# A change to a kernel

A Trainium2 kernel in raw Bass. Each change is traced through the code before it is run; then its result is given, and at the end why.

## The inputs

From the reference program:

~~~python
kernel_name = 'mk_decoder_postln_d1_seqx_r8_3276b5'
~~~

The reference program's inputs, by name, type and shape:

~~~text
x: float32 [8, 128, 128]
ctx_1024: float32 [8, 77, 128]
L0_attn_w_qkv: float32 [128, 384]
L0_attn_b_qkv: float32 [384]
L0_attn_w_out: float32 [128, 128]
L0_attn_b_out: float32 [128]
L0_xattn_Wq: float32 [128, 128]
L0_xattn_bq: float32 [128]
L0_xattn_Wk: float32 [128, 128]
L0_xattn_bk: float32 [128]
L0_xattn_Wv: float32 [128, 128]
L0_xattn_bv: float32 [128]
L0_xattn_Wo: float32 [128, 128]
L0_xattn_bo: float32 [128]
L0_ffn_gate_w: float32 [128, 8]
L0_ffn_w1: float32 [8, 128, 512]
L0_ffn_b1: float32 [8, 512]
L0_ffn_w2: float32 [8, 512, 128]
L0_ffn_b2: float32 [8, 128]
~~~

## The kernel

This version passes the check below. Parts that the changes do not touch are left out, as marked.

~~~python
from contextlib import ExitStack
import concourse.bass as bass
from concourse import mybir
F32 = mybir.dt.float32
I32 = mybir.dt.int32
U32 = mybir.dt.uint32
BF16 = mybir.dt.bfloat16
ACT = mybir.ActivationFunctionType
ALU = mybir.AluOpType
AX = mybir.AxisListType
P = 128
B, S, D = 8, 128, 128
H, HD = 16, 8
G, J = 4, 4
Q = 32
NQ = S // Q
W = 16
SK = 77
BAND = 32
E, FF = 8, 512
FC = FF // P
EPS = 1e-5
MASKED = -1e30
NB = B * S // P + E - 1
GATE, TOKEN = D, D + 1
RW = D + 2
NO_TOKEN = B * S
CAPACITY = B * S
SLOTS = E * CAPACITY + (E - 1) * P
PACK = 8
class Chain:
    pass
def build(nc, t, out, slots):
    with ExitStack() as ctx:
        def sb(name, shape, dt=F32):
            return ctx.enter_context(nc.sbuf_tensor(name, shape, dt))
        def sem(name):
            return ctx.enter_context(nc.semaphore(name))
        ps = ctx.enter_context(nc.psum_tensor("ps", [P, 8, 512], F32))
        bank = lambda i: ps[:, i, :]
        BACK, FEAT, AV, OUT = 4, 5, 6, 7
        PLACE, SPARE = 0, 2
        UNITS = 2 * B
# ... lines 44 to 63 left out
        before = sb("before", [P, P], BF16)
# ... lines 65 to 70 left out
        neg_half = sb("neg_half", [P, 4])
# ... lines 72 to 110 left out
        qx = sb("qx", [P, B, NQ, J, Q])
# ... lines 112 to 124 left out
        stats = sb("stats", [S, B, 6])
        mv = sb("mv", [S, B, 2])
        var_eps = sb("var_eps", [S, B])
        rstd = sb("rstd", [S, B])
        def attention(name, n_keys, scale, masked, at):
            c = Chain()
            c.n_keys, c.scale, c.masked, c.at = n_keys, scale, masked, at
# ... lines 132 to 189 left out
        self_.key_blocks = (1, 2, 0, 3)
        cross.sums = tuple((i, 3, NQ, 0) for i in range(3))
        cross.key_blocks = (0, 1, 2)
        self_.loads_v, cross.loads_v = ((0, 32), (1, 32), (2, 32), (3, 32)), ((0, 32), (1, 32), (2, SK - 64))
        s_x = [sem(f"s_x{half}") for half in range(2)]
        s_context = sem("s_context")
        s_context_t_ps = sem("s_context_t_ps")
        s_context_t = sem("s_context_t")
        shifted = sb("shifted", [P, B, E])
        exps = sb("exps", [P, B, E])
        ranked = sb("ranked", [P, B, E])
        top = sb("top", [P, B])
        top_rank = sb("top_rank", [P, B])
        sum_exps = sb("sum_exps", [P, B])
        rank = sb("rank", [P, E])
        rank_i = sb("rank_i", [P, E], I32)
        chosen = sb("chosen", [P, 2 * B, E], BF16)
        place = sb("place", [P, B, E])
        slot_f = sb("slot_f", [P, B])
        slot_of = sb("slot_of", [P, B], U32)
        reaches = sb("reaches", [1, E, B])
        n_blocks = sb("n_blocks", [1, E])
        gaps = sb("gaps", [1, E])
        below = sb("below", [1, E, E])
        end_block = sb("end_block", [1, E])
        ended = sb("ended", [1, 16, E])
        skipped = sb("skipped", [1, 16, E])
        n_skipped = sb("n_skipped", [1, 16])
        first_row = sb("first_row", [1, 16], I32)
        n_ended = sb("n_ended", [1, 16])
        digits = sb("digits", [1, 2, PACK])
        packs_f = sb("packs_f", [1, 2])
        packs = sb("packs", [1, 2], I32)
        vx_flat = vx[:].rearrange("p b c j w g -> p (b c j w g)")
        w1_all = vx_flat[:, 0:E * FF].rearrange("p (e f) -> p e f", e=E)
        w2_all = sb("w2_all", [P, E, FC, D])
        qx_flat = qx[:].rearrange("p b a j y -> p (b a j y)")
        xin = qx_flat[:, 0:NB * RW].rearrange("p (j r) -> p j r", j=NB)
        normed = qx_flat[:, NB * RW:NB * (RW + D)].rearrange("p (j r) -> p j r", j=NB)
        xin_t = av_all[:].rearrange("p b u s -> p (b u s)")[:, 0:NB * P].rearrange("p (j r) -> p j r", j=NB)
        hid = pt[:].rearrange("p n k -> p (n k)")[:, 0:2 * FC * P].rearrange("p (a c n) -> p a c n", a=2, c=FC)
        pad = sb("pad", [P, PACK, RW])
        gated = sb("gated", [P, 2, D])
        s_chosen = sem("s_chosen")
        s_rank_i = sem("s_rank_i")
        s_rank = sem("s_rank")
        s_logits_ps = sem("s_logits_ps")
        BATCHES = ((0, 4), (4, 6), (6, 8))
        s_top = sem("s_top")
        s_shifted = sem("s_shifted")
        s_ranked = sem("s_ranked")
        s_top_rank = sem("s_top_rank")
        s_exps = sem("s_exps")
        s_sums = sem("s_sums")
        s_token = sem("s_token")
        s_place_ps = sem("s_place_ps")
        s_placed = sem("s_placed")
        s_mine = sem("s_mine")
        s_slot_f = sem("s_slot_f")
        s_routed = sem("s_routed")
        s_reaches = sem("s_reaches")
        s_n_blocks = sem("s_n_blocks")
        s_gaps = sem("s_gaps")
        s_below = sem("s_below")
        s_end_block = sem("s_end_block")
        s_ended = sem("s_ended")
        s_skipped = sem("s_skipped")
        s_n_skipped = sem("s_n_skipped")
        s_first_row = sem("s_first_row")
        s_n_ended = sem("s_n_ended")
        s_digits = sem("s_digits")
        s_packs_f = sem("s_packs_f")
        s_packs = sem("s_packs")
        s_w1_all = sem("s_w1_all")
        s_w2_all = sem("s_w2_all")
        s_sorted = [sem(f"s_sorted{i}") for i in range(len(BATCHES))]
        s_xin_t_ps = sem("s_xin_t_ps")
        s_cur = sem("s_cur")
        s_up_ps = sem("s_up_ps")
        s_hid = sem("s_hid")
        s_down_ps = sem("s_down_ps")
        s_plus_b2 = sem("s_plus_b2")
        s_gated = sem("s_gated")
        s_fin_stats = sem("s_fin_stats")
        s_fin_mv = sem("s_fin_mv")
        s_fin_var = sem("s_fin_var")
        s_fin_rstd = sem("s_fin_rstd")
        s_fin = sem("s_fin")
        s_out = sem("s_out")
        s_xin = [sem(f"s_xin{j}") for j in range(NB)]
        s_xin_t = sem("s_xin_t")
        ROWS = B // 2
        CH = 2
        NCH = B // CH
        def spread_head(c, queue, half, j, s):
            for i, n in c.loads_v:
                queue.dma_start(vx[Q * j:Q * j + n, halves(half), i, j, :, :],
                                v_sb[Q * i:Q * i + n, halves(half), j, :, :]).then_inc(s, 16)
        halves = lambda half: slice(ROWS * half, ROWS * half + ROWS)
        pair = lambda n: 2 * (n % 2)
        of_pair = lambda k: slice(CH * k, CH * k + CH)
        PAIRS = 2 * NCH
        def expert(packed, j):
            return (packed[j // PACK] // E ** (j % PACK)) % E
        block = ctx.enter_context(nc.Block())
        @block.sync
        def _(sp):
            for half in range(2):
                sp.dma_start(x0[:, halves(half), :], t["x"][halves(half)].rearrange("b s d -> s b d")).then_inc(s_x[half], 16)
            b_qkv = t["L0_attn_b_qkv"]
            col = lambda v: v.rearrange("(p a) -> p a", a=1)
            row = lambda v: v.rearrange("(a d) -> a d", a=1).broadcast_to([P, D])
            for i, v in ((0, b_qkv[0:D]), (1, b_qkv[D:2 * D]), (4, b_qkv[2 * D:])):
                sp.dma_start(bias_cols[:, i:i + 1], col(v)).then_inc(s_small, 16)
            sp.dma_start(bias_rows[:, 0, :], row(t["L0_attn_b_out"])).then_inc(s_small, 16)
            sp.dma_start(w_out[:], t["L0_attn_w_out"]).then_inc(s_small, 16)
            sp.dma_start(context[:], t["ctx_1024"].rearrange("b s d -> s b d")).then_inc(s_context, 16)
            for i, n in enumerate(("Wq", "Wk", "Wv", "Wo")):
                sp.dma_start(w_cross[:, i, :], t["L0_xattn_" + n]).then_inc(s_w_cross, 16)
            for i, v in ((2, t["L0_xattn_bq"]), (3, t["L0_xattn_bk"]), (5, t["L0_xattn_bv"])):
                sp.dma_start(bias_cols[:, i:i + 1], col(v)).then_inc(s_w_late, 16)
            sp.dma_start(bias_rows[:, 1, :], row(t["L0_xattn_bo"])).then_inc(s_w_late, 16)
            sp.dma_start(b1_rows[:], t["L0_ffn_b1"].rearrange("e (c p) -> (e c) p", p=P)).then_inc(s_w_late, 16)
            sp.dma_start(gate_w[:], t["L0_ffn_gate_w"]).then_inc(s_w_late, 16)
            def spread_values(c, half, heads):
                sp.wait_ge(c.s_v_sb, half + 1)
                if not c.masked:
                    sp.wait_ge(s_av_ps, (half + 1) * B)
                for j in heads:
                    spread_head(c, sp, half, j, c.s_vx[half])
            sp.wait_ge(s_vx_zero, 2)
            spread_values(self_, 0, range(J - 1))
            spread_values(self_, 1, range(J))
            sp.dma_start(b2_all[:].rearrange("p e d -> p (e d)"),
                         t["L0_ffn_b2"].rearrange("(a e) d -> a (e d)", a=1).broadcast_to([P, E * D])).then_inc(s_b2_all, 16)
            def load_w2(first, after):
                sp.wait_ge(s_av_ps, after)
                sp.dma_start(w2_all[:, first:first + 2], t["L0_ffn_w2"][first:first + 2].rearrange("e (c p) d -> p e c d", p=P)).then_inc(s_w2_all, 16)
            load_w2(0, 4)
            load_w2(2, 6)
            spread_values(cross, 0, range(J))
            load_w2(4, 11)
            load_w2(6, 13)
            spread_values(cross, 1, range(J))
            sp.wait_ge(s_pad, 2)
            parts = slots.rearrange("(p n) r -> p (n r)", p=P)
            pads = pad[:].rearrange("p a r -> p (a r)")
            for first in range(0, SLOTS // P, PACK):
                end = min(first + PACK, SLOTS // P)
                sp.wait_ge(s_av_ps, UNITS + 2 + first // PACK)
                sp.dma_start(parts[:, first * RW:end * RW], pads[:, 0:(end - first) * RW]).then_inc(s_prefilled, 16)
            sp.wait_ge(s_av_ps, 2 * UNITS)
            sp.dma_start(w1_all, t["L0_ffn_w1"].rearrange("e d f -> d e f")).then_inc(s_w1_all, 16)
            sp.wait_ge(s_first_row, 1)
            row_of_block = lambda j: sp.value_load(first_row[0:1, j:j + 1], min_val=0, max_val=SLOTS - P)
            ahead = [row_of_block(j) for j in range(3)]
            for s_batch, (first, end) in zip(s_sorted, BATCHES):
                sp.wait_ge(s_batch, 16 * (end - first))
            for j in range(NB):
                row = ahead[j] if j < len(ahead) else row_of_block(j)
                sp.dma_start(xin[:, j, :], slots[bass.ds(row, P), :]).then_inc(s_xin[j], 16)
        @block.gpsimd
        def _(pool):
            g = nc.gpsimd
            g.memset(ones[:], 1.0).then_inc(s_ones, 1)
            g.iota(row_i[:], pattern=[[1, Q]], base=0, channel_multiplier=0).then_inc(s_iota, 1)
            pool.wait_ge(s_ones, 1)
            g.affine_select(out=ident[:], in_=ones[:], compare_op=ALU.is_equal, fill=0.0, base=0,
                            pattern=[[-1, P]], channel_multiplier=1).then_inc(s_ident, 1)
            for a, (at, _, n) in enumerate(self_.windows):
                last = g.iota(rel_i[:, at:at + n], pattern=[[1, n]], base=-Q if a else 0, channel_multiplier=0)
            last.then_inc(s_iota, 1)
            pool.wait_ge(s_iota, 2)
            g.tensor_copy(row_f[:], row_i[:]).then_inc(s_const, 1)
            g.tensor_copy(rel[:], rel_i[:]).then_inc(s_const, 1)
            g.memset(vx_flat[:, 0:4096], 0.0).then_inc(s_vx_zero, 1)
            g.memset(ones_bf[:], 1.0).then_inc(s_sort_half, 1)
            g.memset(wide[:], 1.0).then_inc(s_wide, 1)
            g.memset(neg_half[:], -0.5).then_inc(s_neg_half, 1)
            g.iota(rank_i[:], pattern=[[-1, E]], base=E, channel_multiplier=0).then_inc(s_rank_i, 1)
            g.iota(x2_rows[:, :, TOKEN:RW].bitcast(I32), pattern=[[S, B], [0, 1]], base=0, channel_multiplier=1).then_inc(s_token, 1)
            g.memset(pad[:, :, 0:TOKEN], 0.0).then_inc(s_pad, 1)
            g.iota(pad[:, :, TOKEN:RW].bitcast(I32), pattern=[[0, PACK], [0, 1]], base=NO_TOKEN, channel_multiplier=0).then_inc(s_pad, 1)
            g.memset(prob_x[:], 0.0).then_inc(s_pads, 1)
            g.iota(sizes_i[:], pattern=[[P, B]], base=0, channel_multiplier=0).then_inc(s_sort_half, 1)
# ... lines 375 to 380 left out
            last.then_inc(s_bases, 1)
            pool.wait_ge(s_rank_i, 1)
            g.tensor_copy(rank[:], rank_i[:]).then_inc(s_rank, 1)
            pool.wait_ge(s_same_row, 1)
            g.tensor_copy(twice_bf[:].rearrange("p (h y) -> p h y", h=2), same_row[:].unsqueeze(1).broadcast_to([P, 2, Q])).then_inc(s_twice_bf, 1)
            pool.wait_ge(s_sort_half, 4)
            g.affine_select(out=before[:], in_=ones_bf[:], compare_op=ALU.is_ge, fill=0.0, base=-1,
                            pattern=[[1, P]], channel_multiplier=-1).then_inc(s_sort, 1)
            g.tensor_copy(sizes[:], sizes_i[:]).then_inc(s_sort, 1)
            g.tensor_copy(blocks[:], blocks_i[:]).then_inc(s_sort, 1)
            g.affine_select(out=up_to[:], in_=up_to[:], compare_op=ALU.is_ge, fill=0.0, base=0,
                            pattern=[[1, E], [-1, E]], channel_multiplier=0).then_inc(s_sort, 1)
            pool.wait_ge(s_bases, 3)
            g.tensor_copy(bases[:], bases_i[:]).then_inc(s_sort, 1)
            g.tensor_copy(starts[:], starts_i[:]).then_inc(s_sort, 1)
            def residual():
                pool.wait_ge(self_.s_out_bias, 1)
                g.tensor_tensor(x_bo[:], x0[:], out_bias[:, 0, :].unsqueeze(1).broadcast_to([S, B, D]), ALU.add).then_inc(self_.s_x_bo, 1)
            def residual_pair(k):
                pool.wait_ge(cross.s_out_bias, 1)
                pool.wait_ge(s_normed, k + 1)
                g.tensor_tensor(x_bo[:, of_pair(k), :], x1[:, of_pair(k), :], out_bias[:, 1, :].unsqueeze(1).broadcast_to([S, CH, D]),
                                ALU.add).then_inc(cross.s_x_bo, 1)
            def power(n):
                pool.wait_ge(s_var_eps, n + 1)
                r = of_pair(n % NCH)
                g.tensor_tensor(rstd[:, r], var_eps[:, r], neg_half[:, 0:CH], ALU.pow).then_inc(s_rstd, 1)
            def queries(half):
                pool.wait_ge(self_.s_qn, half + 1)
                g.tensor_scalar(qx[:, halves(half), :, J - 1, :].rearrange("p b a y -> p (b a) y"),
                                qn[:, halves(half), :].rearrange("p b (a y) -> p (b a) y", y=Q),
                                head_mask[:, J - 1:J], 1.0, ALU.mult, ALU.mult).then_inc(self_.s_qx_pool, 1)
            def queries_pair(k):
                pool.wait_ge(cross.s_qn, k + 1)
                for j in range(J):
                    last = g.tensor_scalar(qx[:, of_pair(k), :, j, :].rearrange("p b a y -> p (b a) y"),
                                           qn[:, of_pair(k), :].rearrange("p b (a y) -> p (b a) y", y=Q),
                                           head_mask[:, j:j + 1], 1.0, ALU.mult, ALU.mult)
                last.then_inc(cross.s_qx_pool, 1)
            pool.wait_ge(s_head_mask, 1)
            queries(0)
            pool.wait_ge(s_vx_zero, 2)
            pool.wait_ge(self_.s_v_sb, 1)
            spread_head(self_, g, 0, J - 1, s_vx_last)
            queries(1)
            pool.wait_ge(s_pt, 2)
            residual()
            def sort_tiles(i):
                first, end = BATCHES[i]
                if i == 0:
                    pool.wait_ge(s_prefilled, 16 * -(-(SLOTS // P) // PACK))
                    pool.wait_ge(s_token, 1)
                pool.wait_ge(s_normed, NCH + end // CH)
                pool.wait_ge(s_routed, 2 * i + 2)
                for b in range(first, end):
                    g.indirect_dma_start(slots[:, :], bass.IndirectOffsetOnAxis(ap=slot_of[:, b:b + 1], axis=0), x2_rows[:, b, :], None).then_inc(s_sorted[i], 16)
            for n in range(PAIRS):
                power(n)
                if n >= 1 and n <= NCH:
                    queries_pair(n - 1)
                if n < NCH:
                    residual_pair(n)
                if n == PAIRS - 2:
                    sort_tiles(0)
            sort_tiles(1)
            sort_tiles(2)
            out_rows = out.rearrange("b s d -> (b s) d")
            def rows_out(j):
                pool.wait_ge(s_fin, j + 1)
                g.indirect_dma_start(out_rows, bass.IndirectOffsetOnAxis(ap=xin[:, j, TOKEN:RW].bitcast(U32), axis=0), normed[:, j, :], None,
                                     bounds_check=B * S - 1, oob_is_err=False).then_inc(s_out, 16)
            for j in range(NB):
                pool.wait_ge(s_fin_var, j + 1)
                g.tensor_tensor(rstd[:, j % 2:j % 2 + 1], var_eps[:, j % 2:j % 2 + 1], neg_half[:, 0:1], ALU.pow).then_inc(s_fin_rstd, 1)
                if j >= 1:
                    rows_out(j - 1)
            rows_out(NB - 1)
            pool.wait_ge(s_out, 16 * NB)
        @block.tensor
        def _(pe):
            mm, tr = nc.tensor.matmul, nc.tensor.transpose
            def project(w, x_t, half, n, to_bank, s):
                mm(bank(to_bank)[:, 0:ROWS * n], w, x_t[:, halves(half), 0:n], start=True, stop=True).then_inc(s, 1)
            def project_values(c, half, to_bank):
                by_rows = c.w[2].rearrange("p (g j d) -> p j d g", g=G, j=J)
                for i in range(ROWS):
                    last = mm(bank(to_bank)[0:c.n_keys, i * D:(i + 1) * D], c.kv_t[:, ROWS * half + i, 0:c.n_keys], by_rows,
                              start=True, stop=True)
                last.then_inc(c.s_v_ps, 1)
            def value_bias(c):
                mm(bank(OUT)[:, c.at * D:c.at * D + D], bias_cols[:, 4 + c.at:5 + c.at].broadcast_to([P, P]), c.w[3],
                   start=True, stop=True).then_inc(s_bias_ps, 1)
            def scores(m):
                c, n = chains[m // UNITS], m % UNITS
                b, half = divmod(n, 2)
                if m >= 2:
                    pe.wait_ge(s_prob, m - 1)
                if c.masked and n in (0, 2 * ROWS):
                    pe.wait_ge(c.s_qx_dve, b // ROWS + 1)
                    pe.wait_ge(c.s_qx_pool, b // ROWS + 1)
                    pe.wait_ge(c.s_kn, b // ROWS + 1)
                if not c.masked and n % (2 * CH) == 0:
                    pe.wait_ge(c.s_qx_pool, b // CH + 1)
                    if n == 0:
                        pe.wait_ge(c.s_kn, 2)
                rows = [slice(Q * (2 * half + i), Q * (2 * half + i) + Q) for i in range(2)]
                to = [bank(pair(m) + i) for i in range(2)]
                if c.masked:
                    for i in range(2):
                        for h in range(2):
                            mm(to[i][64 * h:64 * h + 64, 0:320], twice_bf[rows[i], :], band[rows[i], :], start=True, stop=False,
                               tile_position=(rows[i].start, 64 * h), skip_group_check=True)
                for a, (at, key, size) in enumerate(c.windows):
                    for i in range(2):
                        for h in range(2):
                            last = mm(to[i][64 * h:64 * h + 64, at:at + size], qx[rows[i], b, a, 2 * h:2 * h + 2, :].rearrange("p j y -> p (j y)"),
                                      c.kn[rows[i], b, key:key + size], start=not c.masked, stop=not c.masked or a == NQ - 1,
                                      tile_position=(rows[i].start, 64 * h), skip_group_check=True)
                last.then_inc(s_scores, 1)
            def values(m):
# ... lines 501 to 503 left out
                if n == 0:
                    pe.wait_ge(c.s_vx[0], 16 * (J - 1 if c.masked else J) * len(c.loads_v))
                if m == 0:
                    pe.wait_ge(s_vx_last, 16 * len(c.loads_v))
                if n == 2 * ROWS:
                    pe.wait_ge(c.s_vx[1], 16 * J * len(c.loads_v))
                if u == 0 and m >= 2:
                    pe.wait_ge(s_av, m // 2)
                size = 10 if c.masked else 3 * NQ
                blocks_of = pt[:, n % 4, 0:2 * size * Q].rearrange("p (g k y) -> p g k y", g=2, y=Q)
                for k, (i, (first, step, number, query)) in enumerate(zip(c.key_blocks, c.sums)):
                    for h in range(2):
                        o = bank(AV)[64 * h:64 * h + 64, u * S + query:u * S + query + number * Q]
                        last = mm(o, vx[:, b, i, :, :, 2 * u + h].rearrange("p j w -> p (j w)"), blocks_of[:, h, first:first + step * (number - 1) + 1:step, :],
                                  start=k == 0, stop=k == len(c.sums) - 1, tile_position=(0, 64 * h), skip_group_check=True)
                last.then_inc(s_av_ps, 1)
            def filler(b, n):
                for _ in range(n):
                    mm(bank(b), ones_bf[:], wide[:], start=True, stop=True)
            def back(n):
                if n == 0:
                    pe.wait_ge(cross.s_kn, 2)
                for i in range(CH):
                    pe.wait_ge(s_av, CH * n + i + 1)
                    for u in range(2):
                        at = i * 2 * S + u * S
                        last = tr(bank(BACK)[:, at:at + S], av_all[:, CH * (n % NCH) + i, u, :], ident[:])
                last.then_inc(s_back, 1)
            def features(n):
                pe.wait_ge(s_att, n + 1)
                for i in range(CH):
                    last = tr(bank(BACK)[:, i * S:(i + 1) * S], att[:, CH * (n % NCH) + i, :], ident[:])
                last.then_inc(s_att_t_ps, 1)
            def project_out(n):
                c, k = chains[n // NCH], n % NCH
                pe.wait_ge(c.s_x_bo, 1 if c.masked else k + 1)
                if n == 0:
                    pe.wait_ge(cross.s_v_sb, 1)
                mm(bank(OUT)[:, 0:CH * D], ident[:], x_bo[:, of_pair(k), :].rearrange("p b d -> p (b d)"), start=True, stop=False)
                pe.wait_ge(s_att_t, n + 1)
                for i in range(CH):
                    last = mm(bank(OUT)[:, i * D:(i + 1) * D], att_t[:, CH * k + i, :], c.w[3], start=False, stop=i == CH - 1)
                last.then_inc(s_out_ps, 1)
            def normed_features(n):
                c, k = chains[n // NCH], n % NCH
                pe.wait_ge(s_normed, n + 1)
                if n == 0:
                    pe.wait_ge(cross.s_v_sb, 2)
                elif n <= NCH:
                    pe.wait_ge(cross.s_qn, n)
                for i in range(CH):
                    last = tr(bank(FEAT)[:, i * S:(i + 1) * S], c.to[:, CH * k + i, :], ident[:])
                last.then_inc(s_feat_ps, 1)
            def next_queries(k):
                pe.wait_ge(s_feat, k + 1)
                mm(bank(FEAT)[:, CH * S:2 * CH * S], cross.w[0], xt[:, of_pair(k), :], start=True, stop=True).then_inc(cross.s_q_ps, 1)
            def gate(k):
                pe.wait_ge(s_feat, NCH + k + 1)
                for b in range(CH * k, CH * k + CH):
                    last = mm(bank(FEAT)[:, 2 * S + b * E:2 * S + (b + 1) * E], x2_t[:, b, :], gate_w[:], start=True, stop=True)
                last.then_inc(s_logits_ps, 1)
            def context_features():
                for half in range(2):
                    for i in range(ROWS):
                        last = tr(bank(BACK + half)[:, i * 96:i * 96 + SK], context[:, ROWS * half + i, :], ident[0:SK, 0:SK])
                    if half == 0:
                        last = tr(bank(BACK)[:, ROWS * 96:ROWS * 96 + E * FC], b1_rows[:], ident[0:E * FC, 0:E * FC])
                    last.then_inc(s_context_t_ps, 1)
            def keep_clock(b, n):
                for _ in range(n):
                    mm(bank(b)[:, 0:P], ones[:], ones[:], start=True, stop=True)
# ... lines 575 to 612 left out
            LAST_STEPS = (3, 1, 5, 4, 1, 0)
# ... lines 614 to 661 left out
            def features_of_block(j):
                pe.wait_ge(s_xin[j], 16)
                if j >= 2:
                    pe.wait_ge(s_xin_t, j - 1)
                tr(bank(6 + j % 2)[:, 0:P], xin[:, j, 0:D], ident[:]).then_inc(s_xin_t_ps, 1)
            def up(j, slot):
                pe.wait_ge(s_cur, j + 1)
                pe.wait_ge(s_xin_t, j + 1)
                for c in range(FC):
                    last = mm(bank(2 * slot + c // 2)[:, c % 2 * P:(c % 2 + 1) * P], w1_cur[:, slot, c * P:(c + 1) * P],
                              xin_t[:, j, :], start=True, stop=True)
                    if c % 2:
                        last.then_inc(s_up_ps, 1)
            def down(j, slot, first=False):
                e = expert(packed, j)
                if not first:
                    pe.wait_ge(s_gated, j - 1)
                for c in range(FC):
                    if c % 2 == 0:
                        pe.wait_ge(s_hid, 2 * j + c // 2 + 1)
                    last = mm(bank(4 + slot)[:, 0:D], hid[:, slot, c, :], w2_all[:, bass.ds(e, 1), c, :].rearrange("p a n -> p (a n)"),
                              start=c == 0, stop=c == FC - 1)
                last.then_inc(s_down_ps, 1)
# ... lines 685 to 700 left out
        def _(act):
            copy = lambda o, i: nc.scalar.activation(o, i, ACT.Copy)
            act.dma_start(w_qkv[:], t["L0_attn_w_qkv"]).then_inc(s_w_qkv, 16)
            def queries(half, from_bank):
                act.wait_ge(self_.s_q_ps, half + 1)
                if half == 0:
                    act.wait_ge(self_.s_q_bias, 1)
                nc.scalar.activation(qn[:, halves(half), :].rearrange("p b s -> p (b s)"), bank(from_bank), ACT.Identity,
                                     bias=self_.q_bias[:], scale=self_.scale).then_inc(self_.s_qn, 1)
            def next_queries(k):
                act.wait_ge(cross.s_q_ps, k + 1)
                if k == 0:
                    act.wait_ge(cross.s_q_bias, 1)
                nc.scalar.activation(qn[:, of_pair(k), :].rearrange("p b s -> p (b s)"), bank(FEAT)[:, CH * S:2 * CH * S], ACT.Identity,
                                     bias=cross.q_bias[:], scale=cross.scale).then_inc(cross.s_qn, 1)
            def values(c, half, from_bank):
                act.wait_ge(c.s_v_ps, half + 1)
                if half == 0 and c.masked:
                    act.wait_ge(s_v_ones, 1)
                if not c.masked:
                    act.wait_ge(self_.s_vx[half], 16 * (J - 1 + half) * len(self_.loads_v))
                    if half == 0:
                        act.wait_ge(s_vx_last, 16 * len(self_.loads_v))
                n = c.n_keys
                copy(v_sb[0:n, halves(half), :, 0:HD, :].rearrange("p b j d g -> p (b j) (d g)"),
                     bank(from_bank)[0:n, :].rearrange("p (n m) -> p n m", m=HD * G)).then_inc(c.s_v_sb, 1)
            def exponentials(m):
                c, n = chains[m // UNITS], m % UNITS
                act.wait_ge(s_mx, m + 1)
                if m >= 2:
                    act.wait_ge(s_pt, m - 1)
                for i in range(2):
                    for a, (at, _, size) in enumerate(c.windows):
                        o = c.prob[:, n % 2, i, at:at + size] if c.masked else c.prob[:, n % 2, i, a, 0:size]
                        last = nc.scalar.activation(o, bank(pair(m) + i)[:, at:at + size], ACT.Exp, bias=mx[:, m % 2, i, a:a + 1])
                last.then_inc(s_prob, 1)
            def read_values(b):
                act.wait_ge(s_av_ps, 2 * b + 2)
                copy(av_all[:, b % B].rearrange("p u s -> p (u s)"), bank(AV)[:, 0:2 * S]).then_inc(s_av, 1)
            def att_features(n):
                act.wait_ge(s_att_t_ps, n + 1)
                copy(att_t[:, of_pair(n % NCH), :].rearrange("p b s -> p (b s)"), bank(BACK)[:, 0:CH * S]).then_inc(s_att_t, 1)
            def normed_features(n):
                act.wait_ge(s_feat_ps, n + 1)
                to = xt if n < NCH else x2_t
                copy(to[:, of_pair(n % NCH), :].rearrange("p b s -> p (b s)"), bank(FEAT)[:, 0:CH * S]).then_inc(s_feat, 1)
            def exps_of_shifts(i):
                tiles = slice(*BATCHES[i])
                act.wait_ge(s_shifted, i + 1)
                nc.scalar.activation(exps[:, tiles, :], shifted[:, tiles, :], ACT.Exp).then_inc(s_exps, 1)
            def context_columns(half):
                act.wait_ge(s_context_t_ps, half + 1)
                copy(context_t[:, halves(half), 0:SK],
                     bank(BACK + half)[:, 0:ROWS * 96].rearrange("p (b s) -> p b s", s=96)[:, :, 0:SK]).then_inc(s_context_t, 1)
                if half == 0:
                    copy(b1_t[:], bank(BACK)[:, ROWS * 96:ROWS * 96 + E * FC]).then_inc(s_b1_sb, 1)
# ... lines 757 to 791 left out
            def block_features(j):
                act.wait_ge(s_xin_t_ps, j + 1)
                copy(xin_t[:, j, :], bank(6 + j % 2)[:, 0:P]).then_inc(s_xin_t, 1)
            def hidden(j, slot):
                for c in range(FC):
                    if c % 2 == 0:
                        act.wait_ge(s_up_ps, 2 * j + 1 + c // 2)
                    last = nc.scalar.activation(hid[:, slot, c, :], bank(2 * slot + c // 2)[:, c % 2 * P:(c % 2 + 1) * P], ACT.Gelu, bias=b1_cur[:, slot, c:c + 1])
                    if c % 2:
                        last.then_inc(s_hid, 1)
# ... lines 802 to 808 left out
        def _(dve):
            v = nc.vector
            def query_bias(c):
                v.tensor_scalar(c.q_bias[:], bias_cols[:, 2 * c.at:2 * c.at + 1], c.scale, None, ALU.mult).then_inc(c.s_q_bias, 1)
            def keys(c, half, from_bank):
                dve.wait_ge(c.s_k_ps, half + 1)
                n = c.n_keys
                v.tensor_scalar(c.kn[:, halves(half), 0:n], bank(from_bank)[:, 0:ROWS * n].rearrange("p (b s) -> p b s", b=ROWS),
                                bias_cols[:, 2 * c.at + 1:2 * c.at + 2], None, ALU.add).then_inc(c.s_kn, 1)
            def queries(half):
                dve.wait_ge(self_.s_qn, half + 1)
                for j in range(J - 1):
                    last = v.tensor_scalar(qx[:, halves(half), :, j, :].rearrange("p b a y -> p (b a) y"),
                                           qn[:, halves(half), :].rearrange("p b (a y) -> p (b a) y", y=Q),
                                           head_mask[:, j:j + 1], None, ALU.mult)
                last.then_inc(self_.s_qx_dve, 1)
            def output_bias(c):
                dve.wait_ge(s_bias_ps, 2)
                v.tensor_tensor(out_bias[:, c.at, :], bank(OUT)[:, c.at * D:c.at * D + D], bias_rows[:, c.at, :], ALU.add).then_inc(c.s_out_bias, 1)
            def maxima(m):
                c = chains[m // UNITS]
                dve.wait_ge(s_scores, m + 1)
                both = ps[:, pair(m):pair(m) + 2, :]
                to = mx[:, m % 2]
                if c.masked:
                    v.tensor_reduce(to[:, :, 1:3], both[:, :, 64:256].rearrange("p g (a k) -> p g a k", a=2), AX.X, ALU.max, negate=True)
                    v.tensor_reduce(to[:, :, 0:4:3], both.rearrange("p g (a k) -> p g a k", a=2)[:, :, :, 0:64], AX.X, ALU.max, negate=True).then_inc(s_mx, 1)
                else:
                    v.tensor_reduce(to, both[:, :, 0:NQ * SK].rearrange("p g (a k) -> p g a k", a=NQ), AX.X, ALU.max, negate=True).then_inc(s_mx, 1)
            def keys_first(m):
                c, n = chains[m // UNITS], m % UNITS
                dve.wait_ge(s_prob, m + 1)
                if m >= 4:
                    dve.wait_ge(s_av_ps, m - 3)
                size = 2 * 320 if c.masked else 2 * NQ * 96
                of = c.prob[:, n % 2].rearrange("p g k -> p (g k)") if c.masked else c.prob[:, n % 2].rearrange("p g a k -> p (g a k)")
                v.transpose(pt[:, n % 4, 0:size], of).then_inc(s_pt, 1)
            def normalise(n):
                dve.wait_ge(s_back, n + 1)
                r = of_pair(n % NCH)
                back = bank(BACK).rearrange("p (b h w) -> p b h w", b=CH, w=W)
                v.reciprocal(rden[:, r, :].unsqueeze(3), back[:, :, :, HD:HD + 1]).then_inc(s_rden, 1)
                dve.wait_ge(s_rden, n + 1)
                v.tensor_tensor(att[:, r, :].rearrange("p b (h d) -> p b h d", d=HD), back[:, :, :, 0:HD],
                                rden[:, r, :].unsqueeze(3).broadcast_to([S, CH, H, HD]), ALU.mult).then_inc(s_att, 1)
            def layer_stats(n):
                dve.wait_ge(s_out_ps, n + 1)
# ... lines 856 to 864 left out
                r = of_pair(n % NCH)
                v.tensor_scalar(var_eps[:, r].unsqueeze(2), mv[:, r, 1:2], EPS, None, ALU.add).then_inc(s_var_eps, 1)
            def layer_norm(n):
                to = chains[n // NCH].to
                dve.wait_ge(s_rstd, n + 1)
                for i in range(CH):
                    b = CH * (n % NCH) + i
                    last = v.tensor_scalar(to[:, b, :], bank(OUT)[:, i * D:(i + 1) * D], mv[:, b, 0:1], rstd[:, b:b + 1], ALU.subtract, ALU.mult)
                last.then_inc(s_normed, 1)
            def choose(i):
# ... lines 875 to 880 left out
                dve.wait_ge(s_top, i + 1)
                v.tensor_tensor(shifted[:, tiles, :], logits, per_token(top), ALU.subtract).then_inc(s_shifted, 1)
                dve.wait_ge(s_shifted, i + 1)
                if i == 0:
                    dve.wait_ge(s_rank, 1)
                v.scalar_tensor_tensor(ranked[:, tiles, :], shifted[:, tiles, :], 0.0, rank[:].unsqueeze(1).broadcast_to([P, n, E]),
                                       ALU.is_equal, ALU.mult).then_inc(s_ranked, 1)
                dve.wait_ge(s_ranked, i + 1)
                v.tensor_reduce(top_rank[:, tiles], ranked[:, tiles, :], AX.X, ALU.max).then_inc(s_top_rank, 1)
                dve.wait_ge(s_top_rank, i + 1)
                v.tensor_tensor(chosen[:, B + BATCHES[i][0]:B + BATCHES[i][1], :], ranked[:, tiles, :], per_token(top_rank), ALU.is_equal).then_inc(s_chosen, 1)
            def slots_of(i):
# ... lines 893 to 897 left out
                v.tensor_tensor(place[:, tiles, :], bank(PLACE)[:, 0:B * E].rearrange("p (b e) -> p b e", e=E)[:, tiles, :],
                                bases[:].unsqueeze(1).broadcast_to([P, n, E]), ALU.add).then_inc(s_placed, 1)
                dve.wait_ge(s_placed, i + 1)
                v.tensor_tensor(place[:, tiles, :], place[:, tiles, :], chosen[:, B + BATCHES[i][0]:B + BATCHES[i][1], :], ALU.mult).then_inc(s_mine, 1)
                dve.wait_ge(s_exps, i + 1)
                v.tensor_reduce(sum_exps[:, tiles], exps[:, tiles, :], AX.X, ALU.add).then_inc(s_sums, 1)
                dve.wait_ge(s_mine, i + 1)
                v.tensor_reduce(slot_f[:, tiles], place[:, tiles, :], AX.X, ALU.add).then_inc(s_slot_f, 1)
                dve.wait_ge(s_sums, i + 1)
                v.reciprocal(x2_rows[:, tiles, GATE:TOKEN], sum_exps[:, tiles].unsqueeze(2)).then_inc(s_routed, 1)
                dve.wait_ge(s_slot_f, i + 1)
                v.tensor_copy(slot_of[:, tiles], slot_f[:, tiles]).then_inc(s_routed, 1)
            def block_table():
# ... lines 911 to 914 left out
                dve.wait_ge(s_reaches, 1)
                v.tensor_reduce(n_blocks[:], reaches[:], AX.X, ALU.add).then_inc(s_n_blocks, 1)
                dve.wait_ge(s_n_blocks, 1)
                v.tensor_tensor(below[:], up_to[:], n_blocks[0:1, :].unsqueeze(1).broadcast_to([1, E, E]), ALU.mult).then_inc(s_below, 1)
                v.tensor_scalar(gaps[:], n_blocks[:], -float(P), float(CAPACITY), ALU.mult, ALU.add).then_inc(s_gaps, 1)
                dve.wait_ge(s_below, 1)
                v.tensor_reduce(end_block[:], below[:], AX.X, ALU.add).then_inc(s_end_block, 1)
                dve.wait_ge(s_end_block, 1)
                v.tensor_tensor(ended[:], blocks[0:1, :].unsqueeze(2).broadcast_to([1, 16, E]), each_block(end_block), ALU.is_ge).then_inc(s_ended, 1)
                dve.wait_ge(s_ended, 1)
                dve.wait_ge(s_gaps, 1)
                v.tensor_tensor(skipped[:], ended[:], each_block(gaps), ALU.mult).then_inc(s_skipped, 1)
                v.tensor_reduce(n_ended[:], ended[:], AX.X, ALU.add).then_inc(s_n_ended, 1)
                dve.wait_ge(s_skipped, 1)
                v.tensor_reduce(n_skipped[:], skipped[:], AX.X, ALU.add).then_inc(s_n_skipped, 1)
                dve.wait_ge(s_n_ended, 1)
                v.scalar_tensor_tensor(digits[:], n_ended[:].rearrange("p (a d) -> p a d", a=2), float(E - 1),
                                       weights[:].unsqueeze(1).broadcast_to([1, 2, PACK]), ALU.min, ALU.mult).then_inc(s_digits, 1)
                dve.wait_ge(s_n_skipped, 1)
                v.tensor_tensor(first_row[:], n_skipped[:], starts[:], ALU.add).then_inc(s_first_row, 1)
                dve.wait_ge(s_digits, 1)
                v.tensor_reduce(packs_f[:], digits[:], AX.X, ALU.add).then_inc(s_packs_f, 1)
                dve.wait_ge(s_packs_f, 1)
                v.tensor_copy(packs[:], packs_f[:]).then_inc(s_packs, 1)
# ... lines 939 to 943 left out
            dve.wait_ge(s_ident, 1)
            v.tensor_reduce(same_row[:], ident[:].rearrange("p (q y) -> p y q", y=Q), AX.X, ALU.add).then_inc(s_same_row, 1)
            v.tensor_reduce(head_mask[:], ident[:].rearrange("p (q j d) -> p j q d", q=4, d=HD), AX.XY, ALU.add).then_inc(s_head_mask, 1)
            dve.wait_ge(s_same_row, 1)
            dve.wait_ge(s_const, 2)
            v.tensor_tensor(row_hot[:], same_row[:], row_f[:], ALU.mult).then_inc(s_row_of, 1)
            dve.wait_ge(s_row_of, 1)
            v.tensor_reduce(row_of[:], row_hot[:], AX.X, ALU.add).then_inc(s_row_of, 1)
            dve.wait_ge(s_row_of, 2)
            v.tensor_scalar(rel[:], rel[:], row_of[:], None, ALU.subtract).then_inc(s_row_of, 1)
            dve.wait_ge(s_row_of, 3)
            v.tensor_tensor(rel[:], rel[:], rel[:], ALU.mult).then_inc(s_row_of, 1)
            dve.wait_ge(s_row_of, 4)
            v.tensor_scalar(band[:], rel[:], float(BAND * BAND), MASKED, ALU.is_gt, ALU.mult).then_inc(s_band, 1)
            dve.wait_ge(s_head_mask, 1)
            dve.wait_ge(s_small, 16 * 5)
# ... lines 960 to 963 left out
            keys(self_, 1, 5)
            maxima(1)
            for c in chains:
                output_bias(c)
            query_bias(cross)
            for m in range(2 * UNITS + 4):
                n, part = (m - 4) // 4, m % 4
                if m < 2 * UNITS:
                    keys_first(m)
                if m + 2 < 2 * UNITS:
                    maxima(m + 2)
                if m == 1:
                    queries(1)
                if m == 2:
                    for half in range(2):
                        keys(cross, half, BACK + half)
                if n >= 0 and part == 0:
                    normalise(n)
                if n >= 0 and part == 2:
                    layer_stats(n)
                if m == 2 * UNITS - 2:
                    choose(0)
                if m == 2 * UNITS - 1:
                    slots_of(0)
                if m == 2 * UNITS:
                    choose(1)
                if m == 2 * UNITS + 2:
                    slots_of(1)
                if n >= 0 and part == 3:
                    layer_norm(n)
            choose(2)
            slots_of(2)
            block_table()
            row = lambda a: a.rearrange("p a n -> p (a n)")
            def load_w1(j, slot):
                v.tensor_copy(w1_cur[:, slot, :], row(w1_all[:, bass.ds(expert(packed, j), 1), :]))
            def load_b1(j, slot):
                v.tensor_copy(b1_cur[:, slot, :], b1_t[:, bass.ds(expert(packed, j) * FC, FC)]).then_inc(s_cur, 1)
            def add_b2(j):
                dve.wait_ge(s_xin_t_ps, j + 1)
                v.scalar_tensor_tensor(xin[:, j, 0:D], row(b2_all[:, bass.ds(expert(packed, j), 1), :]), xin[:, j, GATE:TOKEN],
                                       xin[:, j, 0:D], ALU.mult, ALU.add).then_inc(s_plus_b2, 1)
            def block_out(j, slot, loads, first=False):
                if loads:
                    dve.wait_ge(s_up_ps, 2 * j + 2)
                    load_w1(j + 2, slot)
                if not first:
                    dve.wait_ge(s_fin_stats, j)
                    v.bn_aggr(mv[:, 1 - slot, :], stats[:, 1 - slot, :]).then_inc(s_fin_mv, 1)
                if loads:
                    dve.wait_ge(s_hid, 2 * j + 2)
                    load_b1(j + 2, slot)
                if not first:
                    variance(j - 1, 1 - slot)
                if loads:
                    add_b2(j + 2)
                dve.wait_ge(s_plus_b2, j + 1)
                dve.wait_ge(s_down_ps, j + 1)
                v.scalar_tensor_tensor(gated[:, slot, :], bank(4 + slot)[:, 0:D], xin[:, j, GATE:TOKEN], xin[:, j, 0:D],
                                       ALU.mult, ALU.add).then_inc(s_gated, 1)
                if not first:
                    normalise_block(j - 1, 1 - slot)
                dve.wait_ge(s_gated, j + 1)
                v.bn_stats(stats[:, slot, :], gated[:, slot, :]).then_inc(s_fin_stats, 1)
            def variance(j, slot):
                dve.wait_ge(s_fin_mv, j + 1)
                v.tensor_scalar(var_eps[:, slot:slot + 1], mv[:, slot, 1:2], EPS, None, ALU.add).then_inc(s_fin_var, 1)
            def normalise_block(j, slot):
                dve.wait_ge(s_fin_rstd, j + 1)
                v.tensor_scalar(normed[:, j, :], gated[:, slot, :], mv[:, slot, 0:1],
                                rstd[:, slot:slot + 1], ALU.subtract, ALU.mult).then_inc(s_fin, 1)
            dve.wait_ge(s_packs, 1)
            dve.wait_ge(s_w1_all, 16)
            dve.wait_ge(s_b2_all, 16)
            packed = [dve.value_load(packs[0:1, i:i + 1], min_val=0, max_val=E ** PACK - 1) for i in range(2)]
            for j in range(2):
                load_w1(j, j)
                load_b1(j, j)
            for j in range(2):
                add_b2(j)
            block_out(0, 0, loads=True, first=True)
            for j in range(1, NB):
                block_out(j, j % 2, loads=j + 2 < NB)
            dve.wait_ge(s_fin_stats, NB)
            v.bn_aggr(mv[:, 0, :], stats[:, 0, :]).then_inc(s_fin_mv, 1)
            variance(NB - 1, 0)
            normalise_block(NB - 1, 0)
_INS = ['x', 'ctx_1024', 'L0_attn_w_qkv', 'L0_attn_b_qkv', 'L0_attn_w_out', 'L0_attn_b_out', 'L0_xattn_Wq', 'L0_xattn_bq',
        'L0_xattn_Wk', 'L0_xattn_bk', 'L0_xattn_Wv', 'L0_xattn_bv', 'L0_xattn_Wo', 'L0_xattn_bo', 'L0_ffn_gate_w',
        'L0_ffn_w1', 'L0_ffn_b1', 'L0_ffn_w2', 'L0_ffn_b2']
def kernel(**inputs):
    import numpy as _np
    import concourse.bacc as _bacc
    from concourse import mybir as _mybir
    from concourse.bass_utils import run_bass_kernel_spmd as _run
    nc = _bacc.Bacc("TRN2", target_bir_lowering=False, num_devices=1)
    arrays, aps = {}, {}
    for name in _INS:
        a = _np.ascontiguousarray(inputs[name])
        arrays[f"in_{name}"] = a
        aps[name] = nc.dram_tensor(f"in_{name}", a.shape, _mybir.dt.from_np(a.dtype), kind="ExternalInput").ap()
    out = nc.dram_tensor("out_0", (B, S, D), F32, kind="ExternalOutput").ap()
    slots = nc.dram_tensor("slots", (SLOTS, RW), F32, kind="Internal").ap()
    build(nc, aps, out, slots)
    r = _run(nc, [arrays], core_ids=[0])
    return r.results[0]["out_0"]
~~~

## The check

Each version is built for the chip and then run in the instruction-level simulator with its race detector on. The run must end, and the outputs must be finite and agree with the reference within bounds. A version can fail by a data race, a semaphore race, a deadlock, NaN or inf, wrong values, a read of memory that it has not written, or a refusal by the build. The simulator fills memory that was never written with NaN and refuses most reads of bytes that still belong to an earlier tile.

## Change 1, to the kernel above

~~~diff
--- before.py
+++ after.py
@@ -229,7 +229,7 @@
         xin_t = av_all[:].rearrange("p b u s -> p (b u s)")[:, 0:NB * P].rearrange("p (j r) -> p j r", j=NB)
         hid = pt[:].rearrange("p n k -> p (n k)")[:, 0:2 * FC * P].rearrange("p (a c n) -> p a c n", a=2, c=FC)
         pad = sb("pad", [P, PACK, RW])
-        gated = sb("gated", [P, 2, D])
+        gated = sb("gated", [P, 4, D])
         s_chosen = sem("s_chosen")
         s_rank_i = sem("s_rank_i")
         s_rank = sem("s_rank")
@@ -289,6 +289,7 @@
         pair = lambda n: 2 * (n % 2)
         of_pair = lambda k: slice(CH * k, CH * k + CH)
         PAIRS = 2 * NCH
+        FINISHED = [(j, j + 1) for j in range(0, NB - 3, 2)] + [(j,) for j in range(NB - 3, NB)]
         def expert(packed, j):
             return (packed[j // PACK] // E ** (j % PACK)) % E
         block = ctx.enter_context(nc.Block())
@@ -449,11 +450,21 @@
                 pool.wait_ge(s_fin, j + 1)
                 g.indirect_dma_start(out_rows, bass.IndirectOffsetOnAxis(ap=xin[:, j, TOKEN:RW].bitcast(U32), axis=0), normed[:, j, :], None,
                                      bounds_check=B * S - 1, oob_is_err=False).then_inc(s_out, 16)
-            for j in range(NB):
-                pool.wait_ge(s_fin_var, j + 1)
-                g.tensor_tensor(rstd[:, j % 2:j % 2 + 1], var_eps[:, j % 2:j % 2 + 1], neg_half[:, 0:1], ALU.pow).then_inc(s_fin_rstd, 1)
-                if j >= 1:
-                    rows_out(j - 1)
+            def powers_of(i):
+                at = slice(FINISHED[i][0] % 4, FINISHED[i][0] % 4 + len(FINISHED[i]))
+                pool.wait_ge(s_fin_var, i + 1)
+                g.tensor_tensor(rstd[:, at], var_eps[:, at], neg_half[:, 0:len(FINISHED[i])], ALU.pow).then_inc(s_fin_rstd, 1)
+            for i in range(NB // 2 - 1):
+                powers_of(i)
+                if i >= 1:
+                    rows_out(2 * i - 1)
+                rows_out(2 * i)
+            powers_of(NB // 2 - 1)
+            rows_out(NB - 4)
+            powers_of(NB // 2)
+            rows_out(NB - 3)
+            powers_of(NB // 2 + 1)
+            rows_out(NB - 2)
             rows_out(NB - 1)
             pool.wait_ge(s_out, 16 * NB)
         @block.tensor
@@ -1003,35 +1014,44 @@
                 dve.wait_ge(s_xin_t_ps, j + 1)
                 v.scalar_tensor_tensor(xin[:, j, 0:D], row(b2_all[:, bass.ds(expert(packed, j), 1), :]), xin[:, j, GATE:TOKEN],
                                        xin[:, j, 0:D], ALU.mult, ALU.add).then_inc(s_plus_b2, 1)
-            def block_out(j, slot, loads, first=False):
+            def block_out(j, slot):
+                loads = j + 2 < NB
+                group = [i for i, js in enumerate(FINISHED) if js[-1] == j - 1]
                 if loads:
                     dve.wait_ge(s_up_ps, 2 * j + 2)
                     load_w1(j + 2, slot)
-                if not first:
-                    dve.wait_ge(s_fin_stats, j)
-                    v.bn_aggr(mv[:, 1 - slot, :], stats[:, 1 - slot, :]).then_inc(s_fin_mv, 1)
+                for i in group:
+                    aggregate(i)
                 if loads:
                     dve.wait_ge(s_hid, 2 * j + 2)
                     load_b1(j + 2, slot)
-                if not first:
-                    variance(j - 1, 1 - slot)
+                for i in group:
+                    variance(i)
                 if loads:
                     add_b2(j + 2)
                 dve.wait_ge(s_plus_b2, j + 1)
                 dve.wait_ge(s_down_ps, j + 1)
-                v.scalar_tensor_tensor(gated[:, slot, :], bank(4 + slot)[:, 0:D], xin[:, j, GATE:TOKEN], xin[:, j, 0:D],
+                v.scalar_tensor_tensor(gated[:, j % 4, :], bank(4 + slot)[:, 0:D], xin[:, j, GATE:TOKEN], xin[:, j, 0:D],
                                        ALU.mult, ALU.add).then_inc(s_gated, 1)
-                if not first:
-                    normalise_block(j - 1, 1 - slot)
+                for i, js in enumerate(FINISHED):
+                    if len(js) == 2 and js[1] == j - 2:
+                        normalise_block(js[1], i)
+                for i in group:
+                    normalise_block(FINISHED[i][0], i)
                 dve.wait_ge(s_gated, j + 1)
-                v.bn_stats(stats[:, slot, :], gated[:, slot, :]).then_inc(s_fin_stats, 1)
-            def variance(j, slot):
-                dve.wait_ge(s_fin_mv, j + 1)
-                v.tensor_scalar(var_eps[:, slot:slot + 1], mv[:, slot, 1:2], EPS, None, ALU.add).then_inc(s_fin_var, 1)
-            def normalise_block(j, slot):
-                dve.wait_ge(s_fin_rstd, j + 1)
-                v.tensor_scalar(normed[:, j, :], gated[:, slot, :], mv[:, slot, 0:1],
-                                rstd[:, slot:slot + 1], ALU.subtract, ALU.mult).then_inc(s_fin, 1)
+                v.bn_stats(stats[:, j % 4, :], gated[:, j % 4, :]).then_inc(s_fin_stats, 1)
+            def aggregate(i):
+                for j in FINISHED[i]:
+                    dve.wait_ge(s_fin_stats, j + 1)
+                    v.bn_aggr(mv[:, j % 4, :], stats[:, j % 4, :]).then_inc(s_fin_mv, 1)
+            def variance(i):
+                at = slice(FINISHED[i][0] % 4, FINISHED[i][0] % 4 + len(FINISHED[i]))
+                dve.wait_ge(s_fin_mv, FINISHED[i][-1] + 1)
+                v.tensor_scalar(var_eps[:, at].unsqueeze(2), mv[:, at, 1:2], EPS, None, ALU.add).then_inc(s_fin_var, 1)
+            def normalise_block(j, i):
+                dve.wait_ge(s_fin_rstd, i + 1)
+                v.tensor_scalar(normed[:, j, :], gated[:, j % 4, :], mv[:, j % 4, 0:1],
+                                rstd[:, j % 4:j % 4 + 1], ALU.subtract, ALU.mult).then_inc(s_fin, 1)
             dve.wait_ge(s_packs, 1)
             dve.wait_ge(s_w1_all, 16)
             dve.wait_ge(s_b2_all, 16)
@@ -1041,13 +1061,11 @@
                 load_b1(j, j)
             for j in range(2):
                 add_b2(j)
-            block_out(0, 0, loads=True, first=True)
-            for j in range(1, NB):
-                block_out(j, j % 2, loads=j + 2 < NB)
-            dve.wait_ge(s_fin_stats, NB)
-            v.bn_aggr(mv[:, 0, :], stats[:, 0, :]).then_inc(s_fin_mv, 1)
-            variance(NB - 1, 0)
-            normalise_block(NB - 1, 0)
+            for j in range(NB):
+                block_out(j, j % 2)
+            aggregate(len(FINISHED) - 1)
+            variance(len(FINISHED) - 1)
+            normalise_block(NB - 1, len(FINISHED) - 1)
 _INS = ['x', 'ctx_1024', 'L0_attn_w_qkv', 'L0_attn_b_qkv', 'L0_attn_w_out', 'L0_attn_b_out', 'L0_xattn_Wq', 'L0_xattn_bq',
         'L0_xattn_Wk', 'L0_xattn_bk', 'L0_xattn_Wv', 'L0_xattn_bv', 'L0_xattn_Wo', 'L0_xattn_bo', 'L0_ffn_gate_w',
         'L0_ffn_w1', 'L0_ffn_b1', 'L0_ffn_w2', 'L0_ffn_b2']
~~~

### Trace

1. Hunks, in the diff's order.
 - `gated` grows from `[P, 2, D]` to `[P, 4, D]`, which is 1 KiB more per partition.
 - `FINISHED` is a new Python list built from NB.
 - Pool tail: `powers_of(i)` writes `rstd[:, at]` from `var_eps[:, at]` and `neg_half`. The order of `rows_out` is rewritten. It touches `s_fin_var`, `s_fin_rstd`, `s_fin` and `s_out`.
 - Vector tail: `block_out`, `aggregate`, `variance` and `normalise_block` now use slots j % 4 of `gated`, `stats`, `mv`, `var_eps` and `rstd`.
 - The Vector driver loop and its epilogue are rewritten.

2. Values of the list. NB = 8*128/128 + 8 - 1 = 15. `range(0, NB - 3, 2)` gives 0, 2, 4, 6, 8, 10, so groups 0..5 are (0,1) ... (10,11). `range(12, 15)` adds groups 6, 7, 8 = (12,), (13,), (14,). That is nine groups over fifteen blocks. The slices `at` are 0:2 for even pairs and 2:4 for odd pairs, then 0:1, 1:2 and 2:3. None exceeds slot 3. `stats` and `mv` have B = 8 slots, `var_eps` and `rstd` eight columns, and `neg_half` four, so every index is in bounds.

3. Does Pool emit every row once? The loop runs i = 0..5, since NB // 2 - 1 = 6.
 - i = 0: power 0, row 0.
 - i = 1: power 1, rows 1 and 2.
 - i = 3: power 3, rows 5 and 6.
 - i = 5: power 5, rows 9 and 10.
 - Tail: power 6, row 11; power 7, row 12; power 8, rows 13 and 14.
 Fifteen DMAs result, and `pool.wait_ge(s_out, 16 * NB)` expects 240. The count agrees.

4. Vector order. In `block_out(j)`, `js[-1] == j - 1` makes the group empty at j = 0, 1, 3, 5, 7, 9 and 11.
 - j = 2: group 0. It aggregates blocks 0 and 1, takes the variance, then normalises block 0.
 - j = 3: `js[1] == j - 2` matches js[1] = 1, so block 1 is normalised.
 - j = 4: group 1, block 2 normalised. j = 5: block 3.
 - j = 12: group 5, block 10.
 - j = 13: the pair loop gives block 11 first, then group 6 gives block 12.
 - j = 14: js[1] would be 12, which no pair has; group 7 gives block 13.
 - Epilogue: group 8, block 14.
 The order is 0..14, so `s_fin` reaches j + 1 exactly with block j, as `rows_out` assumes when it waits `s_fin, j + 1`.

5. Are the statistic counts right? `aggregate(0)` waits `s_fin_stats` 1, then 2, at j = 2, when blocks 0 and 1 have issued their `bn_stats`. It raises `s_fin_mv` to 2, and `variance(0)` waits for 1 + 1 = 2. `aggregate(5)` at j = 12 waits 11 and 12; `variance(5)` waits 12. `aggregate(6)` at j = 13 waits 13, which block 12 supplied; `variance(6)` waits 13. `aggregate(8)` waits 15 after the loop. Each wait needs only earlier Vector instructions, so none can block itself.

6. Can Pool and Vector wait on each other for ever? Vector at j = 2 needs `s_fin_rstd` 1. Pool's power 0 needs `s_fin_var` 1, raised earlier in the same call. Vector at j = 4 needs rstd 2; before power 1, Pool passes only row 0, which needs `s_fin` 1 from j = 2. At j = 6, power 2 sits behind rows 1 and 2, which need `s_fin` 3 from j = 4. At j = 13, block 11 needs rstd 6, already there, and block 12 needs rstd 7. Power 6 sits behind row 10, which needs `s_fin` 11 from j = 12. At j = 14, power 7 sits behind row 11, needing 12 from the first normalise of j = 13. Power 8 sits behind row 12, needing 13, also from j = 13. No cycle appears. Tensor's `pe.wait_ge(s_gated, j - 1)` still receives one increment per block at the same place, before any normalise.

7. Is `rstd` overwritten by Pool while Vector still reads it? Power 2 reuses columns 0:2, read by blocks 0 and 1; Pool has passed `s_fin` 3 for row 2. Power 3 reuses 2:4, read by blocks 2 and 3; row 4 required `s_fin` 5. Power 6 writes column 0, last read by block 8, and row 10 required 11. Power 7 writes column 1 (block 9) and power 8 column 2 (block 10), both behind the same wait. The `rows_out` waits close it.

8. Is `var_eps` overwritten by Vector while Pool reads it? Variance 2 at j = 6 writes 0:2, read by power 0. Vector passed `s_fin_rstd` 1 in `normalise_block(0, 0)`. Variance 6 writes column 0, read by power 4, and rstd 5 was waited for at j = 10. Variance 8 writes column 2, read by power 5, and rstd 6 was waited for at j = 12. Ordered throughout.

9. Vector's own buffers. `gated[j % 4]` is rewritten at j = 4 after block 0 was normalised at j = 2, and `aggregate(1)` has waited `s_fin_stats` 3 and 4 in between. At j = 5, slot 1 was last read at j = 3, before `bn_stats(3)`, whose increment j = 4 awaited. At j = 13, slot 1 held block 9, normalised at j = 11. `mv[0:2]` is rewritten at j = 6 after its last read at j = 3. At j = 13, `aggregate(6)` writes slot 0 while block 11 still needs slot 3; they are disjoint. `stats` slot 0 is rewritten at j = 4 after `aggregate(0)`, whose completion `variance(0)` awaited.

10. Same-engine read-after-write. The Trainium skill's VectorE page says the drain alone does not make this safe, and that a `[P,1]` statistic may be read stale without a semaphore. Here `bn_stats` waits `s_gated, j + 1`, `bn_aggr` waits `s_fin_stats, j + 1`, and `variance` waits the last `s_fin_mv` of its group. `normalise_block` waits `s_fin_rstd, i + 1`, which is downstream of that variance and so of both `bn_aggr` results. The second block of a pair waits the same value and reads its own column. Every link has a wait.

11. Removed waits. Odd calls no longer wait `s_fin_stats, j`. `load_w1` still follows `s_up_ps`, `load_b1` follows `s_hid`, `add_b2` follows `s_xin_t_ps`, and the gating op follows `s_plus_b2` and `s_down_ps`. None of these used the lost wait.

12. Are columns 2:4 still in use by the earlier layer norms? `sort_tiles(2)` makes Pool wait `s_normed` NCH + 4 = 8, so all eight pair norms have read `rstd`. Vector's `layer_norm` waited each `s_rstd`, so Pool had finished with the old `var_eps`.

13. Operands. `var_eps[:, at].unsqueeze(2)` and `mv[:, at, 1:2]` are `[P, 2, 1]` or `[P, 1, 1]`, matching each other. Pool's power reads SBUF only, with equal widths on its three operands. `neg_half[:, 0:2]` is exactly what `power(n)` already reads from the Pool memset. The helper functions are defined before the driver loop calls them. Attention, choose and the other omitted parts are assumed not to bear on these lines. The 1 KiB growth is small and the total cannot be formed.

14. Weighing. No count, slot or order was found broken. The riskiest new access is Pool's two-column write of `rstd`, while the second block of an older pair is normalised a call late. The wait `pool.wait_ge(s_fin, j + 1)` in the preceding `rows_out` closes it. The version should run to the end with agreeing values.

Verdict before the run: it passes the check (chance of passing: 93 in 100).

### Result

The version passed the check. It also gave the right result on a Trainium2 chip.

## Why change 1 passed

A near version failed with a data race:

~~~text
RaceCondition: Single-core race (core 0)
READ(qx) without proper synchronization with prior op WRITE(qx) which is DVE instruction #328, but this READ is only synchronized with DVE instructions through #327. The current op is SDMA packets on SWDGE queue 0 (qPoolDynamic) engines 0,1,2,3,4,5,6,7,8,9,10,11,12,13,14,15 (#23 on engine 0).
[cut]
~~~

From that version to this one:

~~~diff
--- before.py
+++ after.py
@@ -1034,9 +1034,9 @@
                 v.scalar_tensor_tensor(gated[:, j % 4, :], bank(4 + slot)[:, 0:D], xin[:, j, GATE:TOKEN], xin[:, j, 0:D],
                                        ALU.mult, ALU.add).then_inc(s_gated, 1)
-                for i in group:
-                    normalise_block(FINISHED[i][0], i)
                 for i, js in enumerate(FINISHED):
                     if len(js) == 2 and js[1] == j - 2:
                         normalise_block(js[1], i)
+                for i in group:
+                    normalise_block(FINISHED[i][0], i)
                 dve.wait_ge(s_gated, j + 1)
                 v.bn_stats(stats[:, j % 4, :], gated[:, j % 4, :]).then_inc(s_fin_stats, 1)
~~~

The easiest place to break is the meaning of `s_fin`: it is a count. `pool.wait_ge(s_fin, j + 1)` in `rows_out` says that block j is stored only if Vector normalises the blocks in order 0, 1, 2 ... 14. `FINISHED` holds pairs up to (10, 11), then (12,), (13,), (14,). A pair's second block is normalised one call late, so only `block_out(13)` normalises two blocks: 11, by `js[1] == j - 2`, and 12, by `group`. The passing version runs the `FINISHED` loop first, so increment 12 comes from block 11 and increment 13 from block 12.

The near version ran the group loop first. Increment 12 then came with block 12, and `rows_out(11)` could start its DMA of `normed[:, 11, :]` before that row was written. `normed` is a view of `qx`. The message fits: an SWDGE read of `qx` ordered through Vector #327 but not after write #328, likely blocks 12 and 11 respectively. The message names neither the row nor the block.

The rule comes from the code: a counting semaphore identifies a block only by the order of its increments. Reuse of the `rstd` columns is held by the same waits: power 6 rewrites `rstd` column 0 only after `rows_out(10)` has seen `s_fin` 11.

The trace in hindsight. The forecast was right. Step 4 decided it: at j = 13 "the pair loop gives block 11 first, then group 6 gives block 12", so `s_fin` j + 1 belongs to block j. The near run shows that this order matters.

Step 11 is false in "Odd calls no longer wait `s_fin_stats, j`": at j = 13 group 6 is (12,), and `aggregate(6)` waits `s_fin_stats` 13, which is j. Only odd calls 1 to 11 lost that wait; nothing depends on it. Step 13's remark on the omitted parts rests on unprinted lines.

The passing run settles that there is no deadlock and that the values agree. The chip run gave the right result too.

To carry over. When blocks are finished in groups while a consumer waits for count j + 1 before it takes block j, list the order of the increments call by call, especially where pairs give way to single blocks: increment j + 1 must come from block j.
